# A change to a kernel

A Trainium2 kernel in Tile. Each change is traced through the code before it is run; then its result is given, and at the end why.

## The inputs

From the reference program:

~~~python
kernel_name = 'mk_adj_resnorm_d4_adj_64_5ce835'
~~~

The reference program's inputs, by name, type and shape:

~~~text
x: float32 [3327, 64]
adj: float32 [3327, 3327]
L0_gnn_t: float32 [1]
L1_gnn_att_W: float32 [128, 1]
L1_gnn_att_b: float32 [1]
L2_gnn_W: float32 [2, 128, 64]
L3_gnn_weight: float32 [64, 64]
L3_gnn_bias: float32 [64]
~~~

## The kernel

This version passes the check below. Parts that the changes do not touch are left out, as marked.

~~~python
from contextlib import ExitStack
import numpy as np
import concourse.bass as bass
import concourse.tile as tile
from concourse import mybir
from concourse.masks import make_identity
from concourse._compat import with_exitstack
F32 = mybir.dt.float32
BF16 = mybir.dt.bfloat16
I16 = mybir.dt.int16
I32 = mybir.dt.int32
AF = mybir.ActivationFunctionType
ALU = mybir.AluOpType
AX = mybir.AxisListType
PSUM = bass.MemoryType.PSUM
P = 128
N = 3327
NB = 26
NP = NB * P
D = 64
CW = 416
HALF = NP // 2
NBH = NB // 2
def slot(jb):
    return 2 * (jb % NBH) + jb // NBH
CPH = HALF // CW
QW = NP // 4
CPQ = QW // CW
EARLY = 4
LATE = 2
UNDER_WAY = 4
LN_EPS = 1e-5
MIN_NORM = 1e-15
ATANH_MAX = float(np.float32(1.0 - 1e-7))
MAX_NORM = 1.0 - 0.004
MIN_DIST2 = 1e-7
MAX_EXP = 43.0
NEAR = 63.0
CUBIC_LEAD = -0.4082944518361063
CUBIC_ROOT = -1.39229596292
CUBIC_SHIFT = 0.0453813261445
CUBIC_REST = 1.75705840270866
NEIGH = 100
GROUP = 3
LEAD = 3
STEP = float(2**7)
@with_exitstack
def kernel_body(
    ctx: ExitStack,
    tc: tile.TileContext,
    x_in: bass.AP,
# ... lines 52 to 58 left out
):
    nc = tc.nc
    const = ctx.enter_context(tc.tile_pool(name="const", bufs=1))
    small = ctx.enter_context(tc.tile_pool(name="small", bufs=2))
    xpool = ctx.enter_context(tc.tile_pool(name="xpool", bufs=2))
    early = ctx.enter_context(tc.tile_pool(name="early", bufs=1))
    x0 = xpool.tile([P, NB, D], F32, tag="x", name="x0")
    for h in range(2):
        nc.sync.dma_start(
            x0[:, h::2, :], x_in[h * HALF : (h + 1) * HALF].rearrange("(c p) d -> p c d", p=P)
        )
    ident = const.tile([P, P], F32, name="ident")
    make_identity(nc, ident)
    attw_sb = const.tile([D, 2], F32, name="attw_sb")
    w2_dg = const.tile([P, 4, P], F32, name="w2_dg")
    w3_dg = const.tile([P, P], F32, name="w3_dg")
    b3_sb = const.tile([P, 1], F32, name="b3_sb")
    nc.vector.memset(w2_dg, 0.0)
    nc.vector.memset(w3_dg, 0.0)
    nc.vector.memset(b3_sb, 0.0)
    attb_sb = const.tile([P, 1], F32, name="attb_sb")
    with nc.allow_non_contiguous_dma(reason="two short columns"):
        nc.scalar.dma_start(attw_sb, att_w.rearrange("(t d) o -> d (t o)", d=D))
        for h in range(2):
            rows = slice(h * D, (h + 1) * D)
            nc.scalar.dma_start(
                w2_dg[rows, :, rows], w2.rearrange("k (t p) d -> p (k t) d", p=D)
            )
            nc.scalar.dma_start(w3_dg[rows, rows], w3)
        nc.scalar.dma_start(b3_sb[:D, :], b3.rearrange("(d o) -> d o", o=1))
    nc.scalar.dma_start(attb_sb, att_b.partition_broadcast(P))
    wl_neg = const.tile([D, P], F32, name="wl_neg")
    nc.vector.memset(wl_neg, -1.0)
    nc.vector.tensor_scalar(wl_neg, wl_neg, attw_sb[:, 0:1], None, ALU.mult)
    attw_dg = const.tile([P, 4], F32, name="attw_dg")
    w_last = const.tile([P, 4], F32, name="w_last")
    nc.vector.memset(attw_dg, 0.0)
    nc.vector.memset(w_last, 0.0)
    with nc.allow_non_contiguous_dma(reason="short columns"):
        for h in range(2):
            rows, two = slice(h * D, (h + 1) * D), slice(2 * h, 2 * h + 2)
            nc.scalar.dma_start(
                attw_dg[rows, two], att_w.rearrange("(t d) o -> d (t o)", d=D)
# ... lines 102 to 107 left out
    ones = const.tile([P, 1], F32, name="ones")
    nc.vector.memset(ones, 1.0)
    real = const.tile([P, NB], F32, name="real")
# ... lines 111 to 115 left out
    tri_f = const.tile([P, P], F32, name="tri_f")
# ... lines 117 to 125 left out
    tri = const.tile([P, P], BF16, name="tri")
    nc.vector.tensor_copy(tri, tri_f)
    rest = const.tile([P, P], BF16, name="rest")
    nc.vector.tensor_scalar(rest, tri_f, -1.0, -STEP, ALU.mult, ALU.add)
    center = const.tile([P, P], F32, name="center")
    nc.vector.memset(center, 0.0)
    for h in range(2):
        rows = slice(h * D, (h + 1) * D)
        nc.vector.memset(center[rows, rows], -1.0 / D)
    nc.vector.tensor_tensor(center, center, ident, ALU.add)
    center2 = const.tile([P, D], F32, name="center2")
    nc.vector.tensor_tensor(center2, center[:, :D], center[:, D:], ALU.add)
    nc.vector.tensor_scalar(w3_dg, w3_dg, float(2**27), None, ALU.mult)
    all_m = const.tile([P, P], F32, name="all_m")
    nc.vector.tensor_copy(all_m, ident)
    for h in range(2):
        rows, last = slice(h * D, (h + 1) * D), slice((h + 1) * D - 1, (h + 1) * D)
        nc.vector.tensor_scalar(all_m[rows, last], ident[rows, last], -1.0, None, ALU.add)
    def block(pool, jb, **kw):
        at = pool.tile([P, NP], F32, **kw)
        nc.sync.dma_start(at, adjT[jb * P : (jb + 1) * P, :])
        return at
    kept = {jb: block(early, jb, name=f"kept_{jb}") for jb in range(NB - EARLY, NB)}
    def bc(v, width=D):
        return v.unsqueeze(2).to_broadcast([P, NB, width])
    def stat(tag):
        return small.tile([P, NB], F32, tag=tag, name=tag)
    def dot(nat, a, b, tag):
        prod = nat.tile([P, NB, D], F32, tag="prod", name=f"prod_{tag}")
        if a is b:
            nc.scalar.activation(prod, a, AF.Square)
        else:
            nc.vector.tensor_tensor(prod, a, b, ALU.mult)
        r = stat(tag)
        nc.vector.tensor_reduce(r, prod, axis=AX.X, op=ALU.add)
        return r
    last_sqrt = [None]
    def rsqrt(v, tag, w=NB):
        r0 = stat(f"{tag}_r0")[:, :w]
        last_sqrt[0] = nc.scalar.activation(r0, v, AF.Sqrt)
        nc.vector.reciprocal(r0, r0)
        t = stat(f"{tag}_t")[:, :w]
        nc.vector.tensor_tensor(t, v, r0, ALU.mult)
        nc.vector.tensor_tensor(t, t, r0, ALU.mult)
        nc.vector.tensor_scalar(t, t, -0.5, 1.5, ALU.mult, ALU.add)
        r = stat(f"{tag}_r")[:, :w]
        nc.vector.tensor_tensor(r, r0, t, ALU.mult)
        return r
    def layernorm(nat, h, xn):
        mean = stat("ln_mean")
        nc.vector.tensor_reduce(mean, h, axis=AX.X, op=ALU.add)
        nc.vector.tensor_scalar(mean, mean, 1.0 / D, None, ALU.mult)
        nc.vector.tensor_tensor(h, h, bc(mean), ALU.subtract)
        var = dot(nat, h, h, "ln_var")
        nc.vector.tensor_scalar(var, var, 1.0 / D, LN_EPS, ALU.mult, ALU.add)
        nc.vector.tensor_tensor(xn, h, bc(rsqrt(var, "ln")), ALU.mult)
    def to_columns(ps, src, width, dst, name):
        for g in range(0, NB, 4):
            n = min(4, NB - g)
            pt = ps.tile([P, 4 * P], F32, tag="pt", name=f"pt_{name}_{g}")
            for c in range(n):
                nc.tensor.transpose(pt[:width, c * P : (c + 1) * P], src[:, slot(g + c), :], ident)
            copy = nc.vector.tensor_copy if (g // 4) % 2 else nc.scalar.copy
            copy(dst[:width, g * P : (g + n) * P], pt[:width, : n * P])
    def by_half(v):
        return v.rearrange("p (n h) d -> p n h d", h=2)
    def stack_columns(ps, src, dst, name):
        pairs = by_half(src)
        for g in range(0, NBH, 4):
            n = min(4, NBH - g)
            pt = ps.tile([P, 4 * P], F32, tag="pt", name=f"pt_{name}_{g}")
            for c in range(n):
                nc.tensor.transpose(
                    pt[:, c * P : (c + 1) * P],
                    pairs[:, g + c].rearrange("p h d -> p (h d)"),
                    ident,
                )
            copy = nc.vector.tensor_copy if (g // 4) % 2 else nc.scalar.copy
            copy(dst[:, g * P : (g + n) * P], pt[:, : n * P])
    def unstack_rows(ps, src, name):
        for g in range(0, NBH, 4):
            n = min(4, NBH - g)
            pt = ps.tile([P, 4, 2, D], F32, tag="pr", name=f"pr_{name}_{g}")
            for c in range(n):
                nc.tensor.transpose(
                    pt[:, c].rearrange("p h d -> p (h d)"),
                    src[:, (g + c) * P : (g + c + 1) * P],
                    ident,
                )
            yield g, n, pt[:, :n]
    def add_halves(acc, w, at, start, stop):
        for c in range(CPH):
            for h in range(2):
                o = h * HALF + c * CW
                nc.tensor.matmul(
                    acc[c][h * D : (h + 1) * D, :], w, at[:, o : o + CW], start=start, stop=stop
                )
    def to_rows(ps, src, width, name):
        per = 512 // width
        for g, n in ((0, 7), (7, 6), (13, 7), (20, 6)):
            pt = ps.tile([P, per, width], F32, tag="pr", name=f"pr_{name}_{g}")
            for c in range(n):
                nc.tensor.transpose(
                    pt[:, c, :], src[:width, (g + c) * P : (g + c + 1) * P], ident[:width, :width]
                )
            yield g, n, pt[:, :n, :]
    @with_exitstack
    def layers(ctx, x2, kept, ready, ahead_ctx, strm):
        nat = ctx.enter_context(tc.tile_pool(name="nat", bufs=1))
        cols = ctx.enter_context(tc.tile_pool(name="cols", bufs=2))
        l3m = ctx.enter_context(tc.tile_pool(name="l3m", bufs=4))
        in_order = ctx.enter_context(ExitStack())
        in_order.enter_context(tc.manual_schedule(engines={mybir.EngineType.PE}))
        groups = [(g, min(4, NBH - g)) for g in range(0, NBH, 4)]
        def to_stack(ps, src, dst, g, n, copy, name):
            pt = ps.tile([P, 4 * P], F32, tag="pt", name=f"pt_{name}_{g}")
            for c in range(n):
                nc.tensor.transpose(
                    pt[:, c * P : (c + 1) * P],
                    by_half(src)[:, g + c].rearrange("p h d -> p (h d)"), ident,
                )
            copy(dst[:, g * P : (g + n) * P], pt[:, : n * P])
        def node_products(ps, hT, w, g, n, name):
            pt = ps.tile([P, 4, 2, D], F32, tag="pn", name=f"pn_{name}_{g}")
            for c in range(n):
                nc.tensor.matmul(
                    pt[:, c].rearrange("p h d -> p (h d)"),
                    hT[:, (g + c) * P : (g + c + 1) * P], w, start=True, stop=True,
                )
            return pt[:, :n]
        x3 = xpool.tile([P, NB, D], F32, tag="x", name="x3")
        hT = cols.tile([P, HALF], F32, tag="hT", name="hT_0")
        with tc.tile_pool(name="l2p", bufs=2, space=PSUM) as l2p, tc.tile_pool(
            name="l2a", bufs=CPH, space=PSUM
        ) as l2a:
            for g, n in groups:
                to_stack(l2p, x2, hT, g, n, nc.scalar.copy, "x2")
            for k in range(2):
                hw = nat.tile([P, NB, D], F32, tag="hw", name=f"hw_{k}")
                nxt = cols.tile([P, HALF], F32, tag="hT", name=f"hT_{k + 1}")
                acc = [l2a.tile([P, CW], F32, tag="acc", name=f"acc2_{k}_{c}") for c in range(CPH)]
                for c, (g, n) in enumerate(groups):
                    pn = node_products(l2p, hT, w2_dg[:, 2 * k, :], g, n, f"l2_{k}")
                    nc.vector.tensor_copy(by_half(hw)[:, g : g + n], pn)
                    nc.tensor.matmul(
                        acc[c], w2_dg[:, 2 * k + 1, :], hT[:, c * CW : (c + 1) * CW],
                        start=True, stop=False,
                    )
                warm = small.tile([P, 1], F32, tag="warm", name=f"warm_{k}")
                nc.scalar.activation(warm, ones, AF.Tanh)
                def add(c, jb, at, last):
                    for h in range(2):
                        o = h * HALF + c * CW
                        nc.tensor.matmul(
                            acc[c][h * D : (h + 1) * D, :], hw[:, slot(jb), :], at[:, o : o + CW],
                            start=False, stop=last,
                        )
                stay = list(kept)
                others = [jb for jb in range(NB) if jb not in kept and jb not in ready]
                share = -(-len(others) // (len(stay) - 2))
                order = list(ready)
                for i, jb in enumerate(stay[:-2]):
                    order += [jb] + others[i * share : (i + 1) * share]
                seen = {}
                for jb in order:
                    at = ready.get(jb, kept.get(jb))
                    if at is None:
                        at = seen[jb] = block(strm, jb, tag="at", name=f"at_l2_{k}_{jb}")
                    for c in range(CPH):
                        add(c, jb, at, False)
                for c in range(CPH):
                    for jb in stay[-2:]:
                        add(c, jb, kept[jb], jb == stay[-1])
                    nc.scalar.activation(nxt[:, c * CW : (c + 1) * CW], acc[c], AF.Tanh)
                ready = {jb: seen[jb] for jb in list(seen)[-UNDER_WAY:]}
                hT = nxt
        ahead_ctx.close()
        l3n = ctx.enter_context(tc.tile_pool(name="l3n", bufs=1, reuse_waits="tile"))
        hid = l3n.tile([P, NB, D], F32, name="hid")
        sq = l3n.tile([P, NB, D], F32, name="sq")
        var = stat("l_var")
        xT = cols.tile([P, HALF], F32, tag="hT", name="xT_3")
        s12 = l3n.tile([P, NB, 2, D], BF16, name="s12")
        s3 = l3n.tile([P, NB, D], BF16, name="s3")
        l3w = ctx.enter_context(tc.tile_pool(name="l3w", bufs=2, reuse_waits="tile"))
        l3c = ctx.enter_context(
            tc.tile_pool(name="l3c", bufs=1, space=PSUM, reuse_waits="tile")
        )
        cnt = [l3c.tile([P, 2, 512], F32, name=f"cnt_{c}")[:, :, :CW] for c in range(2)]
        steps = [(h, jb) for h in range(2) for jb in range(NB - 1, -1, -1)]
        mask, ws = {}, {}
        def masks(q):
            if q >= len(steps):
                return
            h, jb = steps[q]
            half = slice(h * HALF, (h + 1) * HALF)
            if jb in kept and jb >= NB - EARLY:
                at = kept[jb][:, half]
            else:
                at = l3w.tile([P, HALF], F32, tag="ah", bufs=4, name=f"ah_{h}_{jb}")
                nc.sync.dma_start(at, adjT[jb * P : (jb + 1) * P, half])
            mask[q] = l3m.tile([P, HALF], BF16, tag="mask", name=f"mask_{h}_{jb}")
            nc.vector.tensor_scalar(mask[q], at, 0.0, None, ALU.not_equal)
        def count(c, mat, q, start):
            for e in range(2):
                of = slice((2 * c + e) * CW, (2 * c + e + 1) * CW)
                nc.tensor.matmul(
                    cnt[c][:, e, :], mat, mask[q][:, of], start=start,
                    stop=(mat is tri), skip_group_check=True,
                )
        def read(q):
            if q >= len(steps):
                return
            h, jb = steps[q]
            for c in range(2):
                w = l3w.tile(
                    [P, 2, CW], BF16, tag=f"w{c}", bufs=LEAD + GROUP + 2, name=f"w_{h}_{jb}_{c}"
                )
                if c:
                    nc.vector.tensor_scalar(w.bitcast(I16), cnt[c], 0.0, None, ALU.max)
                else:
                    nc.scalar.activation(w.bitcast(I16), cnt[c], AF.Relu)
                ws[q, c] = w
        def advance(c, q):
            if q + 1 >= len(steps):
                return
            first = steps[q + 1][1] == NB - 1
            if not first:
                count(c, rest, q, False)
            count(c, tri, q + 1, first)
        def rsqrt_of(v, w):
            nc.vector.tensor_scalar(v, v, 1.0 / D, LN_EPS, ALU.mult, ALU.add)
            return rsqrt(v, "ln", w)
        def spread(v, n):
            return v.unsqueeze(2).to_broadcast([P, n, D])
        masks(0)
        masks(1)
        with tc.tile_pool(name="l3t", bufs=1, space=PSUM, reuse_waits="tile") as l3t:
            for g, n in groups:
                pr = l3t.tile([P, 4, 2, D], F32, tag="pr", bufs=2, name=f"pr_h2_{g}")
                for c in range(n):
                    nc.tensor.matmul(
                        pr[:, c].rearrange("p h d -> p (h d)"),
                        hT[:, (g + c) * P : (g + c + 1) * P], center, start=True, stop=True,
                    )
                sl = slice(2 * g, 2 * (g + n))
                nc.vector.tensor_tensor(
                    hid[:, sl], pr[:, :n].rearrange("p n h d -> p (n h) d"), x2[:, sl], ALU.add
                )
                nc.scalar.activation(sq[:, sl], hid[:, sl], AF.Square)
                nc.vector.tensor_reduce(var[:, sl], sq[:, sl], axis=AX.X, op=ALU.add)
            for part in (groups[:2], groups[2:]):
                sl = slice(2 * part[0][0], 2 * (part[-1][0] + part[-1][1]))
                w = sl.stop - sl.start
                r = rsqrt_of(var[:, sl], w)
                for g, n in part:
                    s = slice(2 * g, 2 * (g + n))
                    o = s.start - sl.start
                    nc.vector.tensor_tensor(
                        x3[:, s], hid[:, s], spread(r[:, o : o + 2 * n], 2 * n), ALU.mult
                    )
            for c in range(2):
                count(c, tri, 0, True)
            for q in range(LEAD):
                read(q)
                masks(q + 2)
                for c in range(2):
                    advance(c, q)
            rr = nat.tile([P, NB, D], F32, tag="hw", name="rr")
            for i, (g, n) in enumerate(groups):
                copy = nc.vector.tensor_copy if i % 2 else nc.scalar.copy
                to_stack(l3t, x3, xT, g, n, copy, "x3")
                pn = node_products(l3t, xT, w3_dg, g, n, "l3").rearrange("p n h d -> p (n h) d")
                sl = slice(2 * g, 2 * (g + n))
                nc.scalar.copy(s12[:, sl, 0, :], pn)
                nc.vector.tensor_tensor(rr[:, sl], pn, s12[:, sl, 0, :], ALU.subtract)
                nc.scalar.copy(s12[:, sl, 1, :], rr[:, sl])
                nc.gpsimd.tensor_tensor(s3[:, sl], rr[:, sl], s12[:, sl, 1, :], ALU.subtract)
        l3a = ctx.enter_context(
            tc.tile_pool(name="l3a", bufs=2, space=PSUM, reuse_waits="tile")
        )
        x4 = xpool.tile([P, NB, D], F32, tag="x", name="x4")
        acc, later = {}, []
        def acc_tile(name):
            return l3a.tile([P, 2, 512], F32, tag="acc", name=name)
        def products(q, c):
            h, jb = steps[q]
            first, last = jb == NB - 1, jb == 0
            if first:
                acc[h, c] = acc_tile(f"acc3_{h}_{c}")[:, :, :CW]
            def high(q, c):
                for e in range(2):
                    nc.tensor.matmul(
                        acc[h, c][:, e, :], s12[:, slot(jb)].rearrange("p t d -> p (t d)"),
                        ws[q, c][:, e, :], start=first, stop=last,
                    )
            later.append((q, c))
            if not last:
                high(q, c)
            if c and (len(later) == 2 * GROUP or last):
                for ql, cl in later:
                    for e in range(2):
                        nc.tensor.matmul(
                            acc[h, cl][e * D : (e + 1) * D, e, :], s3[:, slot(steps[ql][1]), :],
                            ws[ql, cl][:, e, :], start=False, stop=False,
                        )
                later.clear()
                if last:
                    high(q, 0)
                    high(q, 1)
        def sums_out(h):
            accT = cols.tile([P, HALF], F32, tag="hT", name=f"accT_{h}")
            to = [
                accT[:, 2 * c * CW : 2 * (c + 1) * CW].rearrange("p (e k) -> p e k", e=2)
                for c in range(2)
            ]
            nc.scalar.activation(to[0], acc[h, 0], AF.Identity, bias=b3_sb)
            nc.vector.tensor_scalar(to[1], acc[h, 1], b3_sb, None, ALU.add)
            return accT
        def half_out(h, accT):
            pr = acc_tile(f"pr_o_{h}").rearrange("p e k -> p (e k)")[:, : NBH * D]
            pr = pr.rearrange("p (n d) -> p n d", d=D)
            xh, hh, sh = (by_half(t)[:, :, h] for t in (x3, hid, sq))
            for b in range(NBH):
                nc.tensor.matmul(
                    pr[:, b, :], accT[:, b * P : (b + 1) * P], center2, start=True, stop=True
                )
            v = small.tile([P, NBH], F32, tag="v_out", name=f"v_out_{h}")
            for s in (slice(0, 8), slice(8, NBH)):
                nc.vector.tensor_tensor(hh[:, s], pr[:, s], xh[:, s], ALU.add)
                nc.scalar.activation(sh[:, s], hh[:, s], AF.Square)
                nc.vector.tensor_reduce(v[:, s], sh[:, s], axis=AX.X, op=ALU.add)
            r = rsqrt_of(v, NBH)
            xo = by_half(x4)[:, :, h]
            for s in (slice(0, 8), slice(8, NBH)):
                nc.vector.tensor_tensor(xo[:, s], hh[:, s], spread(r[:, s], s.stop - s.start), ALU.mult)
                o = h * HALF
                last = min(s.stop, (N - o) // P)
                nc.sync.dma_start(
                    out[o + s.start * P : o + last * P].rearrange("(c p) d -> p c d", p=P),
                    xo[:, s.start : last],
                )
                if last < s.stop:
                    nc.sync.dma_start(out[o + last * P :], xo[: N - o - last * P, last])
        accT = None
        for q in range(LEAD, len(steps) + LEAD + 1):
            read(q)
            masks(q + 2)
            p = q - LEAD if q < NB + LEAD else q - LEAD - 1
            for c in range(2):
                if q < len(steps):
                    advance(c, q)
                if q != NB + LEAD:
                    products(p, c)
            if q == NB + LEAD - 1:
                accT = sums_out(0)
            if q == NB + LEAD:
                half_out(0, accT)
        half_out(1, sums_out(1))
    x1 = xpool.tile([P, NB, D], F32, tag="x", name="x1")
    with tc.tile_pool(name="l0", bufs=1) as l0:
        hid = l0.tile([P, NB, D], F32, name="hid0")
        nc.vector.tensor_scalar(hid, x0, 0.9, None, ALU.mult)
        layernorm(l0, hid, x1)
    with tc.tile_pool(name="l1", bufs=1) as l1:
        aa = l1.tile([P, NB], F32, name="aa")
        g1 = l1.tile([P, NB], F32, name="g1")
        ga = l1.tile([P, NB], F32, name="ga")
        xn2 = l1.tile([P, NB], F32, name="xn2")
        xn = l1.tile([P, NB], F32, name="xn")
        rxn = l1.tile([P, NB], F32, name="rxn")
        gs = l1.tile([P, NB], F32, name="gs")
        gs2 = l1.tile([P, NB], F32, name="gs2")
        gk = l1.tile([P, NB], F32, name="gk")
        lpn = l1.tile([P, NB], F32, name="lpn")
        flag = l1.tile([1, 1], I32, name="flag")
        with tc.tile_pool(name="l1a", bufs=1) as l1a, tc.tile_pool(
            name="l1ap", bufs=1, space=PSUM
        ) as l1ap:
            prod = l1a.tile([P, NB, D], F32, tag="prod", name="prod_a")
            nc.scalar.activation(prod, x1, AF.Square)
            nc.vector.tensor_reduce(aa, prod, axis=AX.X, op=ALU.add)
            low = stat("low")
            nc.vector.scalar_tensor_tensor(
                low, aa, NEAR, real, op0=ALU.is_lt, op1=ALU.mult
            )
            lows = small.tile([P, 1], F32, tag="lows", name="lows")
            nc.vector.tensor_reduce(lows, low, axis=AX.X, op=ALU.add)
            n_low = l1ap.tile([1, 1], F32, tag="low", name="n_low")
            nc.tensor.matmul(n_low, lows, ones, start=True, stop=True)
            nc.vector.tensor_copy(flag, n_low)
            nc.vector.tensor_scalar(g1, aa, -1.0, 1.0, ALU.mult, ALU.add)
# ... lines 518 to 520 left out
            nc.vector.tensor_scalar(gs, g1, MIN_NORM, -256.0, ALU.max, ALU.mult)
            n2 = stat("n2")
            nc.vector.tensor_scalar(n2, aa, MIN_DIST2, None, ALU.max)
            rn = rsqrt(n2, "pn")
            pn = stat("pn")
            nc.vector.tensor_tensor(pn, n2, rn, ALU.mult)
            nc.vector.tensor_scalar(pn, pn, ATANH_MAX, None, ALU.min)
            lm = stat("lm")
            with tc.issue_after(last_sqrt[0].ins):
                nc.scalar.activation(lpn, pn, AF.Ln, bias=1.0, scale=1.0)
                nc.scalar.activation(lm, pn, AF.Ln, bias=1.0, scale=-1.0)
            nc.vector.tensor_tensor(lpn, lpn, lm, ALU.subtract)
            nc.vector.tensor_tensor(lpn, lpn, rn, ALU.mult)
            nc.vector.tensor_scalar(lpn, lpn, 0.5, None, ALU.mult)
        def near_sphere(mT):
            with tc.tile_pool(name="n1", bufs=1) as n1:
                ljT = n1.tile([P, NP], F32, name="ljT")
                riT = n1.tile([P, HALF], F32, name="riT")
                lb = n1.tile([P, NP], F32, name="lb")
                xv = n1.tile([P, NB, D], F32, name="xv")
                rb = n1.tile([P, NB], F32, name="rb")
                dl = n1.tile([P, NB], F32, name="dl")
                al = n1.tile([P, NB], F32, name="al")
                with tc.tile_pool(name="n1a", bufs=1) as n1a, tc.tile_pool(
                    name="n1p", bufs=2, space=PSUM
                ) as n1p:
                    a3 = aa.unsqueeze(2)
                    nc.vector.reciprocal(ga, g1)
                    nc.vector.tensor_tensor(gk, gs, ga, ALU.mult)
                    nc.vector.tensor_tensor(gs2, gs, gs, ALU.mult)
                    g2 = stat("g2n")
                    nc.vector.tensor_scalar(g2, ga, -2.0, None, ALU.mult)
                    ri = n1a.tile([P, NB, D], F32, name="ri")
# ... lines 554 to 558 left out
                    lj = n1a.tile([P, NB, 2, D], F32, name="lj")
# ... lines 560 to 565 left out
                    for g in range(0, NB, 4):
                        n = min(4, NB - g)
                        pt = n1p.tile([P, 4 * P], F32, tag="pt", name=f"pt_lj_{g}")
                        for c in range(n):
                            nc.tensor.transpose(
                                pt[:, c * P : (c + 1) * P],
                                lj[:, slot(g + c)].rearrange("p e d -> p (e d)"),
# ... lines 573 to 576 left out
                    pr = n1p.tile([P, NBH, 2, 2], F32, tag="pr", bufs=1, name="pr")
# ... lines 578 to 590 left out
                    for g in range(0, NB, 4):
                        n = min(4, NB - g)
                        pl = n1p.tile([P, 4 * P], F32, tag="pl", name=f"pl_{g}")
# ... lines 594 to 614 left out
                TW = [P, 2, CW]
                with tc.tile_pool(name="n1w", bufs=2) as n1w, tc.tile_pool(
                    name="n1c", bufs=1, space=PSUM
                ) as n1c, tc.tile_pool(name="n1q", bufs=3, space=PSUM) as n1q:
                    def load(cp, jb):
                        at = n1w.tile([P, 2, 2 * CW], F32, tag="at", bufs=4, name=f"at1_{cp}_{jb}")
                        rows = adjT[jb * P : (jb + 1) * P, :].rearrange("p (h k) -> p h k", h=2)
                        nc.sync.dma_start(at, rows[:, :, cp * 2 * CW : (cp + 1) * 2 * CW])
                        return at
                    tiles = [(cp, jb, ci) for cp in range(2) for jb in range(NB) for ci in range(2)]
                    us, pqs, a_s, accs = {}, {}, {}, {}
                    def attention(pair):
# ... lines 627 to 630 left out
                        sg = n1w.tile([P, 2, 2 * CW], F32, tag="sg", name=f"sg_{pair}")
# ... lines 632 to 635 left out
                        for ci in range(2):
                            of = slice(ci * CW, (ci + 1) * CW)
                            u = n1w.tile(TW, F32, tag="u", bufs=4, name=f"u_{pair}_{ci}")
                            nc.gpsimd.tensor_tensor(u, sg[:, :, of], at[:, :, of], ALU.mult)
                            us[2 * pair + ci] = u
                    def products(t):
                        if t >= len(tiles):
                            return
                        cp, jb, ci = tiles[t]
                        c = 2 * cp + ci
                        pq = n1q.tile([P, 2, 512], F32, tag="pq", name=f"pq_{t}")[:, :, :CW]
                        for h in range(2):
                            rows = slice(h * D, (h + 1) * D)
                            nc.tensor.matmul(
                                pq[:, h, :], ljT[rows, jb * P : (jb + 1) * P],
                                riT[rows, c * CW : (c + 1) * CW], start=True, stop=True,
                            )
                        pqs[t] = pq
                    def linear(t):
                        if t >= len(tiles):
                            return
                        one = slice(slot(tiles[t][1]), slot(tiles[t][1]) + 1)
                        a_s[t] = n1w.tile(TW, F32, tag="a", bufs=3, name=f"a_{t}")
                        nc.vector.scalar_tensor_tensor(
                            a_s[t], pqs[t], dl[:, one], us.pop(t), op0=ALU.add, op1=ALU.mult
                        )
                        nc.scalar.activation(
                            pqs[t], pqs[t], AF.Square, bias=al[:, one], scale=ga[:, one]
                        )
                    def gather(t):
                        cp, jb, ci = tiles[t]
                        v = n1w.tile(TW, F32, tag="v", name=f"v_{t}")
# ... lines 668 to 671 left out
                        if jb == 0:
                            accs[cp, ci] = n1c.tile(
# ... lines 674 to 697 left out
        def near_end(mT, x2):
            with tc.tile_pool(name="l1e", bufs=1) as l1e, tc.tile_pool(
                name="l1m", bufs=4, space=PSUM
            ) as l1m, tc.tile_pool(name="l1t", bufs=1, space=PSUM) as l1t:
                groups = [(g, min(4, NBH - g)) for g in range(0, NBH, 4)]
                pms = []
                tt = l1t.tile([P, NBH, 2], F32, name="tt")
                prod = l1e.tile([P, NB, D], F32, name="prod_xm")
                sqm = l1e.tile([P, NB, D], F32, name="prod_mm")
                for g, n in groups:
                    pm = l1m.tile([P, 4, 2, D], F32, tag="pm", name=f"pm_{g}")
# ... lines 709 to 725 left out
                def st(tag):
                    return l1e.tile([P, NB], F32, name=f"e_{tag}")
                def of(op, a, b, tag):
                    r = st(tag)
                    vec(r, a, b, op)
                    return r
                def lin(a, scale, shift, tag, op=ALU.add):
                    r = st(tag)
                    sca(r, a, scale, shift, mul, op)
                    return r
# ... lines 736 to 771 left out
                def norm2(al, be, tag):
                    r = of(mul, al, p, f"{tag}_r")
                    bea = of(mul, be, aa, f"{tag}_b")
                    stt(r, r, 2.0, bea, op0=mul, op1=add)
                    vec(r, r, be, mul)
                    t = of(mul, al, al, f"{tag}_t")
                    vec(t, t, q, mul)
                    vec(r, r, t, add)
                    return r
# ... lines 781 to 792 left out
                bx = l1e.tile([P, NB, D], F32, name="bx")
                for (g, n), pm in zip(groups, pms):
                    sl = slice(2 * g, 2 * (g + n))
                    def one(v):
                        return v[:, sl].unsqueeze(2).to_broadcast([P, 2 * n, D])
# ... lines 798 to 800 left out
        def any_norm(m):
            with tc.tile_pool(name="g1", bufs=1) as gp:
                mT = gp.tile([D + 1, NP], F32, name="mTg")
                xv = gp.tile([P, NB, D + 1], F32, name="xvg")
                nrb = gp.tile([P, NB], F32, name="nrb")
                xrT = gp.tile([D + 2, NP], F32, name="xrT")
                xdT = gp.tile([D + 2, NP], F32, name="xdT")
                xeT = gp.tile([D + 2, NP], F32, name="xeT")
                lneg = gp.tile([P, NP], F32, name="lneg")
                a3 = aa.unsqueeze(2)
                with tc.tile_pool(name="g1a", bufs=1) as ga_, tc.tile_pool(
                    name="g1ap", bufs=2, space=PSUM
                ) as gap:
                    for k, (scale, dst) in enumerate(((1.0, xrT), (-2.0, xdT), (-2.0, xeT))):
                        aug = ga_.tile([P, NB, D + 2], F32, tag="aug", bufs=1, name=f"aug{k}")
# ... lines 816 to 822 left out
                    xtan = ga_.tile([P, NB, D], F32, name="xtan")
                    nc.vector.tensor_tensor(xtan, x1, bc(lpn), ALU.mult)
                    xtT = ga_.tile([D, NP], F32, name="xtT")
                    to_columns(gap, xtan, D, xtT, "xt")
                    for c in range(NP // CW):
                        pl = gap.tile([P, CW], F32, tag="pl", name=f"plg_{c}")
# ... lines 829 to 832 left out
                    pr = gap.tile([P, NB], F32, tag="prj", name="prj")
# ... lines 834 to 839 left out
                with tc.tile_pool(name="g1w", bufs=1) as gw, tc.tile_pool(
                    name="g1acc", bufs=1, space=PSUM
                ) as gacc, tc.tile_pool(name="g1p", bufs=2, space=PSUM) as gpp:
                    for q in range(NP // CW):
                        of = slice(q * CW, (q + 1) * CW)
                        acc = gacc.tile([D + 1, CW], F32, tag="acc", name=f"accg_{q}")
                        for jb in range(NB):
                            k = f"{q}_{jb}"
                            at = gw.tile([P, CW], F32, tag="at", bufs=2, name=f"atg_{k}")
                            nc.sync.dma_start(at, adjT[jb * P : (jb + 1) * P, of])
                            den = gpp.tile([P, CW], F32, tag="den", name=f"den_{k}")
                            dist = gpp.tile([P, CW], F32, tag="dist", name=f"dist_{k}")
# ... lines 852 to 854 left out
                            sg = gw.tile([P, CW], F32, tag="sg", name=f"sgg_{k}")
# ... lines 856 to 864 left out
                            dm = gw.tile([P, CW], F32, tag="dm", name=f"dm_{k}")
# ... lines 866 to 869 left out
                            pq = gw.tile([P, CW], F32, tag="pq", name=f"pqg_{k}")
                            stt(pq, dist, MIN_DIST2, dm, op0=ALU.max, op1=ALU.mult)
                            y0 = gw.tile([P, CW], F32, tag="y0", name=f"y0_{k}")
                            act(y0, pq, AF.Ln)
                            act(y0, y0, AF.Exp, scale=-0.5)
                            z = gw.tile([P, CW], F32, tag="z", name=f"z_{k}")
# ... lines 876 to 878 left out
                            st = gw.tile([P, CW], F32, tag="st", name=f"st_{k}")
# ... lines 880 to 883 left out
                            lp = gw.tile([P, CW], F32, tag="lp", name=f"lp_{k}")
# ... lines 885 to 888 left out
                            v = gw.tile([P, CW], F32, tag="v", name=f"vg_{k}")
# ... lines 890 to 894 left out
                with tc.tile_pool(name="g1t", bufs=2, space=PSUM) as gt:
# ... lines 896 to 898 left out
        def any_end(m, x2):
            with tc.tile_pool(name="l1e", bufs=1) as l1e:
# ... lines 901 to 906 left out
                u = l1e.tile([P, NB, D], F32, name="u")
                tmp = l1e.tile([P, NB, D], F32, name="tmp")
# ... lines 909 to 938 left out
                nc.vector.tensor_scalar(pf, rsqrt(on2, "on"), MAX_NORM, 1.0, ALU.mult, ALU.min)
# ... lines 940 to 942 left out
        def blocks_ahead(arm):
            ahead_ctx = arm.enter_context(ExitStack())
            late = ahead_ctx.enter_context(
                tc.tile_pool(name="late", bufs=1, side="right", reuse_waits="tile")
            )
            strm = ahead_ctx.enter_context(
                tc.tile_pool(name="strm", bufs=UNDER_WAY, side="right", reuse_waits="tile")
# ... lines 950 to 957 left out
        with tc.If(n_below == 0) as norms:
            with ExitStack() as arm:
                x2 = xpool.tile([P, NB, D], F32, tag="x", name="x2")
                with tc.tile_pool(name="n1m", bufs=1) as n1m:
                    mT = n1m.tile([P, HALF], F32, name="mT")
# ... lines 963 to 966 left out
        with norms.Else():
            with ExitStack() as arm:
                x2 = xpool.tile([P, NB, D], F32, tag="x", name="x2_any")
                with tc.tile_pool(name="g1m", bufs=1) as g1m:
                    m = g1m.tile([P, NB, D + 1], F32, name="m")
# ... lines 972 to 975 left out
def kernel(x, adj, L0_gnn_t, L1_gnn_att_W, L1_gnn_att_b, L2_gnn_W, L3_gnn_weight, L3_gnn_bias):
# ... lines 977 to 992 left out
    args = [
        nc.dram_tensor(name, a.shape, mybir.dt.from_np(a.dtype), kind="ExternalInput").ap()
        for name, a in arrays.items()
    ]
    args.append(nc.dram_tensor("out_0", (N, D), F32, kind="ExternalOutput").ap())
# ... lines 998 to 1002 left out
~~~

## The check

Each version is built for the chip and then run in the instruction-level simulator with its race detector on. The run must end, and the outputs must be finite and agree with the reference within bounds. A version can fail by a data race, a semaphore race, a deadlock, NaN or inf, wrong values, a read of memory that it has not written, or a refusal by the build. The simulator fills memory that was never written with NaN and refuses most reads of bytes that still belong to an earlier tile. Tile gives a tile its slot at its first write; tiles of one tag take their slots in the order in which the code first writes them, while other ready work may be reordered; a deadlock over slots is found when the kernel is built.

## Change 1, to the kernel above

~~~diff
--- before.py
+++ after.py
@@ -43,6 +43,7 @@
 NEIGH = 100
 GROUP = 3
 LEAD = 3
+AHEAD = 3
 STEP = float(2**7)
 @with_exitstack
 def kernel_body(
@@ -233,7 +234,7 @@
     def layers(ctx, x2, kept, ready, ahead_ctx, strm):
         nat = ctx.enter_context(tc.tile_pool(name="nat", bufs=1))
         cols = ctx.enter_context(tc.tile_pool(name="cols", bufs=2))
-        l3m = ctx.enter_context(tc.tile_pool(name="l3m", bufs=4))
+        l3m = ctx.enter_context(tc.tile_pool(name="l3m", bufs=AHEAD + 3))
         in_order = ctx.enter_context(ExitStack())
         in_order.enter_context(tc.manual_schedule(engines={mybir.EngineType.PE}))
         groups = [(g, min(4, NBH - g)) for g in range(0, NBH, 4)]
@@ -293,25 +294,12 @@
                         at = seen[jb] = block(strm, jb, tag="at", name=f"at_l2_{k}_{jb}")
                     for c in range(CPH):
                         add(c, jb, at, False)
-                for c in range(CPH):
+                for c in range(CPH) if k == 0 else reversed(range(CPH)):
                     for jb in stay[-2:]:
                         add(c, jb, kept[jb], jb == stay[-1])
                     nc.scalar.activation(nxt[:, c * CW : (c + 1) * CW], acc[c], AF.Tanh)
                 ready = {jb: seen[jb] for jb in list(seen)[-UNDER_WAY:]}
                 hT = nxt
-        ahead_ctx.close()
-        l3n = ctx.enter_context(tc.tile_pool(name="l3n", bufs=1, reuse_waits="tile"))
-        hid = l3n.tile([P, NB, D], F32, name="hid")
-        sq = l3n.tile([P, NB, D], F32, name="sq")
-        var = stat("l_var")
-        xT = cols.tile([P, HALF], F32, tag="hT", name="xT_3")
-        s12 = l3n.tile([P, NB, 2, D], BF16, name="s12")
-        s3 = l3n.tile([P, NB, D], BF16, name="s3")
-        l3w = ctx.enter_context(tc.tile_pool(name="l3w", bufs=2, reuse_waits="tile"))
-        l3c = ctx.enter_context(
-            tc.tile_pool(name="l3c", bufs=1, space=PSUM, reuse_waits="tile")
-        )
-        cnt = [l3c.tile([P, 2, 512], F32, name=f"cnt_{c}")[:, :, :CW] for c in range(2)]
         steps = [(h, jb) for h in range(2) for jb in range(NB - 1, -1, -1)]
         mask, ws = {}, {}
         def masks(q):
@@ -319,7 +307,7 @@
                 return
             h, jb = steps[q]
             half = slice(h * HALF, (h + 1) * HALF)
-            if jb in kept and jb >= NB - EARLY:
+            if jb in kept:
                 at = kept[jb][:, half]
             else:
                 at = l3w.tile([P, HALF], F32, tag="ah", bufs=4, name=f"ah_{h}_{jb}")
@@ -358,53 +346,94 @@
             return rsqrt(v, "ln", w)
         def spread(v, n):
             return v.unsqueeze(2).to_broadcast([P, n, D])
-        masks(0)
-        masks(1)
-        with tc.tile_pool(name="l3t", bufs=1, space=PSUM, reuse_waits="tile") as l3t:
-            for g, n in groups:
-                pr = l3t.tile([P, 4, 2, D], F32, tag="pr", bufs=2, name=f"pr_h2_{g}")
+        for q in range(AHEAD + 3):
+            masks(q)
+        ahead_ctx.close()
+        kept = {jb: at for jb, at in kept.items() if jb >= NB - EARLY}
+        l3n = ctx.enter_context(tc.tile_pool(name="l3n", bufs=1, reuse_waits="tile"))
+        hid = l3n.tile([P, NB, D], F32, name="hid")
+        sq = l3n.tile([P, NB, D], F32, name="sq")
+        var = stat("l_var")
+        xT = cols.tile([P, HALF], F32, tag="hT", name="xT_3")
+        s12 = l3n.tile([P, NB, 2, D], BF16, name="s12")
+        s3 = l3n.tile([P, NB, D], BF16, name="s3")
+        rr = nat.tile([P, NB, D], F32, tag="hw", name="rr")
+        l3w = ctx.enter_context(tc.tile_pool(name="l3w", bufs=2, reuse_waits="tile"))
+        l3c = ctx.enter_context(
+            tc.tile_pool(name="l3c", bufs=1, space=PSUM, reuse_waits="tile")
+        )
+        cnt = [l3c.tile([P, 2, 512], F32, name=f"cnt_{c}")[:, :, :CW] for c in range(2)]
+        with tc.tile_pool(name="l3t", bufs=4, space=PSUM, reuse_waits="tile") as l3t:
+            def ps(name):
+                return l3t.tile([P, 4 * P], F32, tag="ps", name=name)
+            def residual(g, n):
+                pr = ps(f"pr_h2_{g}")
                 for c in range(n):
                     nc.tensor.matmul(
-                        pr[:, c].rearrange("p h d -> p (h d)"),
-                        hT[:, (g + c) * P : (g + c + 1) * P], center, start=True, stop=True,
+                        pr[:, c * P : (c + 1) * P], hT[:, (g + c) * P : (g + c + 1) * P], center,
+                        start=True, stop=True,
                     )
                 sl = slice(2 * g, 2 * (g + n))
                 nc.vector.tensor_tensor(
-                    hid[:, sl], pr[:, :n].rearrange("p n h d -> p (n h) d"), x2[:, sl], ALU.add
+                    hid[:, sl], pr[:, : n * P].rearrange("p (n d) -> p n d", d=D), x2[:, sl], ALU.add
                 )
                 nc.scalar.activation(sq[:, sl], hid[:, sl], AF.Square)
                 nc.vector.tensor_reduce(var[:, sl], sq[:, sl], axis=AX.X, op=ALU.add)
-            for part in (groups[:2], groups[2:]):
-                sl = slice(2 * part[0][0], 2 * (part[-1][0] + part[-1][1]))
-                w = sl.stop - sl.start
-                r = rsqrt_of(var[:, sl], w)
+            def scaled(part):
+                sl = slice(2 * part[-1][0], 2 * (part[0][0] + part[0][1]))
+                r = rsqrt_of(var[:, sl], sl.stop - sl.start)
                 for g, n in part:
                     s = slice(2 * g, 2 * (g + n))
                     o = s.start - sl.start
                     nc.vector.tensor_tensor(
                         x3[:, s], hid[:, s], spread(r[:, o : o + 2 * n], 2 * n), ALU.mult
                     )
-            for c in range(2):
-                count(c, tri, 0, True)
-            for q in range(LEAD):
-                read(q)
-                masks(q + 2)
-                for c in range(2):
-                    advance(c, q)
-            rr = nat.tile([P, NB, D], F32, tag="hw", name="rr")
-            for i, (g, n) in enumerate(groups):
-                copy = nc.vector.tensor_copy if i % 2 else nc.scalar.copy
-                to_stack(l3t, x3, xT, g, n, copy, "x3")
-                pn = node_products(l3t, xT, w3_dg, g, n, "l3").rearrange("p n h d -> p (n h) d")
+            def turned(g, n, copy):
+                pt = ps(f"pt_x3_{g}")
+                for c in range(n):
+                    nc.tensor.transpose(
+                        pt[:, c * P : (c + 1) * P],
+                        by_half(x3)[:, g + c].rearrange("p h d -> p (h d)"), ident,
+                    )
+                copy(xT[:, g * P : (g + n) * P], pt[:, : n * P])
+            def factor(g, n):
+                pn = ps(f"pn_l3_{g}")
+                for c in range(n):
+                    nc.tensor.matmul(
+                        pn[:, c * P : (c + 1) * P], xT[:, (g + c) * P : (g + c + 1) * P], w3_dg,
+                        start=True, stop=True,
+                    )
+                pn = pn[:, : n * P].rearrange("p (n d) -> p n d", d=D)
                 sl = slice(2 * g, 2 * (g + n))
                 nc.scalar.copy(s12[:, sl, 0, :], pn)
                 nc.vector.tensor_tensor(rr[:, sl], pn, s12[:, sl, 0, :], ALU.subtract)
                 nc.scalar.copy(s12[:, sl, 1, :], rr[:, sl])
                 nc.gpsimd.tensor_tensor(s3[:, sl], rr[:, sl], s12[:, sl, 1, :], ALU.subtract)
+            def counts(q):
+                read(q)
+                for c in range(2):
+                    advance(c, q)
+            last, second = groups[:1:-1], groups[1::-1]
+            for g, n in last + second:
+                residual(g, n)
+            scaled(last)
+            scaled(second)
+            for c in range(2):
+                count(c, tri, 0, True)
+            counts(0)
+            turned(*last[0], nc.scalar.copy)
+            turned(*last[1], nc.vector.tensor_copy)
+            counts(1)
+            factor(*last[0])
+            factor(*last[1])
+            turned(*second[0], nc.scalar.copy)
+            turned(*second[1], nc.vector.tensor_copy)
+            counts(2)
+            factor(*second[0])
+            factor(*second[1])
         l3a = ctx.enter_context(
             tc.tile_pool(name="l3a", bufs=2, space=PSUM, reuse_waits="tile")
         )
-        x4 = xpool.tile([P, NB, D], F32, tag="x", name="x4")
         acc, later = {}, []
         def acc_tile(name):
             return l3a.tile([P, 2, 512], F32, tag="acc", name=name)
@@ -451,37 +480,49 @@
                     pr[:, b, :], accT[:, b * P : (b + 1) * P], center2, start=True, stop=True
                 )
             v = small.tile([P, NBH], F32, tag="v_out", name=f"v_out_{h}")
-            for s in (slice(0, 8), slice(8, NBH)):
+            parts = (slice(0, 8), slice(8, NBH))
+            yield
+            for s in parts:
                 nc.vector.tensor_tensor(hh[:, s], pr[:, s], xh[:, s], ALU.add)
                 nc.scalar.activation(sh[:, s], hh[:, s], AF.Square)
+            yield
+            for s in parts:
                 nc.vector.tensor_reduce(v[:, s], sh[:, s], axis=AX.X, op=ALU.add)
+            yield
             r = rsqrt_of(v, NBH)
-            xo = by_half(x4)[:, :, h]
-            for s in (slice(0, 8), slice(8, NBH)):
-                nc.vector.tensor_tensor(xo[:, s], hh[:, s], spread(r[:, s], s.stop - s.start), ALU.mult)
+            yield
+            for s in parts:
+                nc.vector.tensor_tensor(
+                    hh[:, s], hh[:, s], spread(r[:, s], s.stop - s.start), ALU.mult
+                )
                 o = h * HALF
                 last = min(s.stop, (N - o) // P)
                 nc.sync.dma_start(
                     out[o + s.start * P : o + last * P].rearrange("(c p) d -> p c d", p=P),
-                    xo[:, s.start : last],
+                    hh[:, s.start : last],
                 )
                 if last < s.stop:
-                    nc.sync.dma_start(out[o + last * P :], xo[: N - o - last * P, last])
-        accT = None
-        for q in range(LEAD, len(steps) + LEAD + 1):
-            read(q)
-            masks(q + 2)
-            p = q - LEAD if q < NB + LEAD else q - LEAD - 1
-            for c in range(2):
-                if q < len(steps):
-                    advance(c, q)
-                if q != NB + LEAD:
-                    products(p, c)
-            if q == NB + LEAD - 1:
-                accT = sums_out(0)
-            if q == NB + LEAD:
-                half_out(0, accT)
-        half_out(1, sums_out(1))
+                    nc.sync.dma_start(out[o + last * P :], hh[: N - o - last * P, last])
+                yield
+        first_out = None
+        with tc.manual_schedule(engines={mybir.EngineType.DVE, mybir.EngineType.Activation}):
+            for q in range(LEAD, len(steps) + LEAD + 1):
+                read(q)
+                masks(q + AHEAD)
+                p = q - LEAD if q < NB + LEAD else q - LEAD - 1
+                for c in range(2):
+                    if q < len(steps):
+                        advance(c, q)
+                    if q != NB + LEAD:
+                        products(p, c)
+                if q == NB + LEAD - 1:
+                    accT = sums_out(0)
+                if q == NB + LEAD:
+                    first_out = half_out(0, accT)
+                if first_out is not None:
+                    next(first_out, None)
+        for _ in half_out(1, sums_out(1)):
+            pass
     x1 = xpool.tile([P, NB, D], F32, tag="x", name="x1")
     with tc.tile_pool(name="l0", bufs=1) as l0:
         hid = l0.tile([P, NB, D], F32, name="hid0")
~~~

### Trace

1. Hunks in order.
- `AHEAD = 3`; `l3m` grows from 4 to 6 slots of `mask` ([128,1664] bf16).
- The closing L2 loop runs `c` reversed for k=1: `acc[c]`, `nxt`.
- `ahead_ctx.close()` and the `l3n`, `l3w`, `l3c` pools move below the first masks.
- `masks`: the test becomes `jb in kept`.
- `masks(0..5)` run before the close; `kept` is then filtered; `rr` is created earlier (tag `hw`).
- `l3t` becomes one tag `ps` of 4 slots; `residual`, `scaled`, `turned`, `factor`, `counts` run groups in a new order.
- `x4` goes; `half_out` becomes a generator that scales `hh` in place and stores from it.
- The main loop calls `masks(q + AHEAD)` under a manual schedule on DVE and Activation.

2. Reversed `c`. `CPH` = 1664/416 = 4, and each `acc[c]` is its own tile in `l2a` (bufs 4). Each gets `start=True` earlier, its `stop` at `stay[-1]`, and a Tanh into its own columns. All four chunks of `nxt` are written in either order.

3. Early masks. `steps[0..5]` are h=0, jb=25..20. Does any reach `l3w.tile` before `l3w` is bound? That needs jb 21 and 20 in `kept`. `EARLY` = 4 gives 22..25. The old guard `jb in kept and jb >= NB - EARLY`, `LATE = 2` and the `late` pool point to two more blocks. The lines that add them in `blocks_ahead` are left out, so this place is not settled by the printed code. The printed part does put these reads before `ahead_ctx.close()`, and `kept = {... if jb >= NB - EARLY}` stops h=1 (q=30, 31) from reading a closed pool: those steps load into `ah`.

4. Which masks are made. The prologue makes 0..5. The loop starts at q=3 with `masks(q + AHEAD)` = 6 and reaches 51 at q=48; later calls return. No gap, no repeat. `advance(c, q)` reads `mask[q]` and `mask[q+1]`, both made earlier: at q=50 it needs 50 and 51.

5. Mask slots with DVE pinned. Mask n needs mask n-6 released. In trip q, mask q+3 needs mask q-3, last read by `count(c, rest, q-3, False)` in trip q-3 on PE. At q=3 that is `counts(0)`. At q=28, mask 31 needs mask 25, whose last reader is the `tri` count in `advance(c, 24)`. Every wait points to an earlier line.

6. `ah` (4 slots): the DMA for step n waits for the DVE mask of the load four back, an earlier trip. `w0`/`w1` have 3+3+2 = 8 slots. `later` is flushed at p=2, 5, ..., 23, at p=25 (`last`), then 28, 31, ... `read(q)` needs w[q-8] released. At q=8, w0 was flushed at p=2, trip 5. After the skip at q=29, p = q-4: w26..28 flush in trip 32, and `read(34)` is the first to need w26. Two trips of margin remain.

7. PSUM. `l3c` holds 2 tiles of 2 banks; `ps` is [128,512] fp32, one bank, 4 slots: 8 banks. Then `l3a` takes 2×2 banks beside `l3c`: 8 again. The transposes write fp32, and each matmul into a `ps` tile writes 128 columns of one bank with `start=True, stop=True`.

8. `ps` rotation. `groups` = (0,4), (4,4), (8,4), (12,1). `groups[:1:-1]` = [(12,1), (8,4)]; `groups[1::-1]` = [(4,4), (0,4)]. Twelve tiles in order: four `pr`, pt12, pt8, pn12, pn8, pt4, pt0, pn4, pn0. pt12 needs a `pr` read by its DVE add. pt4 needs one of the four tiles before it released, such as pt12 by its copy; pn4 likewise, such as pn12 by `nc.scalar.copy(s12[:, sl, 0, :], pn)` and the subtract. All readers precede the waiting write in the code.

9. `scaled`. For `last`: `slice(2*8, 2*(12+1))` = 16..26, width 10; g=12 gives s=24..26, o=8; g=8 gives s=16..24, o=0. For `second`: 0..16; g=4 gives o=8, `r[:, 8:16]`. Both in range. All four `residual` calls write `var` first. The `ln_r0`, `ln_t`, `ln_r` tags have 2 slots for the 2 calls.

10. Layout. `pr[:, : n*P]` as `(n d)` with d=64 gives 2n rows of 64, the same as the old `(n h) d`. `turned(g)` writes `xT` columns g·128.. before `factor(g)` reads them. `s12` and `s3` are written for slots 0..25 before `products`. `rr` takes the single `hw` slot at its first write in `factor`, after the last L2 `add` has read `hw_1`. `xT_3` needs the `hT_1` slot, free since L2. The GpSimd subtract touches SBUF only.

11. The generator. `half_out(0, accT)` starts at q=29 through `next`. Trip 29: `acc_tile("pr_o_0")` and 13 matmuls. Trip 30: add and Square. 31: reduce. 32: `rsqrt_of`. 33 and 34: scale and store. 35: exhausted, `next(..., None)` returns. `pr[:, b, :]` is 256 bytes; b=0..7 fill bank 0, which matches `slice(0, 8)`.

12. Does the delay deadlock on tag `acc` (2 slots)? `sums_out(0)` in trip 28 releases both. `pr_o_0` takes one in trip 29, where `products` is skipped. Trip 30, c=0: `products(26, 0)` writes `acc3_1_0` into the other slot. c=1: `products(26, 1)` writes `acc3_1_1`, which needs `pr_o_0` released. Its readers are `tensor_tensor(hh[:, s], pr[:, s], xh[:, s], ALU.add)`, traced at the end of trip 30, after that matmul. DVE order in trip 30: `read(30)` on `cnt[1]`, `masks(33)`, add, [Square on Activation], add. `read(30)` needs `advance(1, 29)`; mask 33 needs mask 27 released in trip 27 and an `ah` slot from an earlier mask; the adds need the `pr` matmuls of trip 29 and `x3`. None of these lies behind the blocked matmul in PE order. The adds run, the slot frees and PE goes on. `read(31)` needs only `advance(c, 30)`, which precedes the blocked matmul. Were the adds one `yield` later, `read(31)` would still not block them. No cycle forms among the printed instructions; how the builder places a pinned write ahead of the reader that frees its slot, the Trainium skill does not say.

13. In-place output. `hh` is `by_half(hid)[:, :, h]`; the add overwrites it, Square reads it, the multiply has output equal to input exactly, and the DMA reads it after. The halves use even and odd slots, so h=1 never writes what h=0 stores. Tail: o=1664, (3327-1664)//128 = 12, rows 3200..3326 come from `hh[:127, 12]`. Sqrt among the Relu reads is legal on ScalarE.

14. SBUF. Two more mask slots add 2×3328 = 6656 bytes per partition, opened while `late` and `strm` are live. Dropping `x4` frees nothing, since tag `x` keeps 2 slots. The sizes in `blocks_ahead` are left out, so the total cannot be formed.

15. Weighing. No printed line gives a race, an unwritten read or a wrong index. The riskiest access is the first write of `acc3_1_1`, waiting on readers traced later; `next(first_out, None)` in trip 30 closes it, as those adds depend only on earlier PE work. Residual risks, in order of meeting: `kept` lacking 21 and 20, SBUF space, a build-time slot deadlock at trip 30. The forecast is a pass.

Verdict before the run: it passes the check (chance of passing: 66 in 100).

### Result

The version passed the check. It also gave the right result on a Trainium2 chip.

## Why change 1 passed

A near version deadlocked:

~~~text
DeadlockException: Deadlock detected!
Tile x4_2850 (needed by I-3611, InstTensorTensor from kernel.py::497) is waiting for a slot of tag 'x' of pool 'xpool' (bufs=2); all of that tag's slots are held by x1_137, x3_2079.
Tile ah_1_10_3711 (needed by I-3712, InstDMACopy from kernel.py::314) is waiting for a slot of tag 'ah' of pool 'l3w' (bufs=4); all of that tag's slots are held by ah_1_11_3691, ah_1_12_3671, ah_1_13_3639, ah_1_14_3617.
If the tiles on a line above must be live at the same time, raise bufs= for their tag or give some of them another tag.
  line 1041, in kernel: with tile.TileContext(nc) as tc:
~~~

From that version to this one:

~~~diff
--- before.py
+++ after.py
@@ -435,5 +435,4 @@
             tc.tile_pool(name="l3a", bufs=2, space=PSUM, reuse_waits="tile")
         )
-        x4 = xpool.tile([P, NB, D], F32, tag="x", name="x4")
         acc, later = {}, []
         def acc_tile(name):
@@ -493,8 +492,7 @@
             r = rsqrt_of(v, NBH)
             yield
-            xo = by_half(x4)[:, :, h]
             for s in parts:
                 nc.vector.tensor_tensor(
-                    xo[:, s], hh[:, s], spread(r[:, s], s.stop - s.start), ALU.mult
+                    hh[:, s], hh[:, s], spread(r[:, s], s.stop - s.start), ALU.mult
                 )
                 o = h * HALF
@@ -502,8 +500,8 @@
                 nc.sync.dma_start(
                     out[o + s.start * P : o + last * P].rearrange("(c p) d -> p c d", p=P),
-                    xo[:, s.start : last],
+                    hh[:, s.start : last],
                 )
                 if last < s.stop:
-                    nc.sync.dma_start(out[o + last * P :], xo[: N - o - last * P, last])
+                    nc.sync.dma_start(out[o + last * P :], hh[: N - o - last * P, last])
                 yield
         first_out = None
~~~

Tag `x` has two slots (`xpool`, bufs=2). The message shows `x1` still holding one, likely because it is made outside `tc.If` and serves both arms. So `x4` can only take the slot of `x3`, which is last read through `xh` in `half_out(1, ...)`, after the main loop.

By its code the earlier kernel had this same wait, though no message shows it. DVE was unpinned there, so Tile could defer the `xo` multiply. This change pins DVE with `tc.manual_schedule`. In the near version the first `x4` write (I-3611) stands at the end of trip 33 and holds back all later DVE work, which `half_out(1, ...)` needs before `x3` can be released.

The message's second line follows from this. `ah_1_14` to `ah_1_11` are steps 37 to 40, masked in trips 34 to 37, behind the stalled write, so `ah_1_10` gets no slot. The build gave no program.

The passing version writes `tensor_tensor(hh[:, s], hh[:, s], ...)` and stores from `hh`, a view of the live `hid`, so it needs no new slot.

The rule, from the message and the code: a first write on a pinned engine cannot wait for a slot whose release needs later work on that engine in the same pinned region.

The trace in hindsight. The forecast was right, but it missed the risk that mattered. Step 14's "Dropping `x4` frees nothing" holds for bytes only; the removal ends a slot wait that deadlocks under pinned DVE. Tag `x` was never traced, and step 15 ranked `acc3_1_1` riskiest. Steps 5, 6, 12 and 13 carried the pass, and their counts recompute. Steps 3 and 14 rested on left-out lines of `blocks_ahead`. The pass settles them: `kept` holds blocks 21 and 20, and SBUF fits. It also settles step 12: the build accepts the `acc3_1_1` wait. That step's "one `yield` later" case was not run.

To carry over. When a change puts an engine under `tc.manual_schedule`, list every tile first written on that engine in the pinned region, name the holders of its tag's slots, and check that one holder is released without later work on that engine. Count tiles made before an enclosing `tc.If` as possible holders, and treat a removed tile as a removed wait.
